# Reordering the numerator and denominator recurrences of the attention scan on the Vector engine, and moving the carry copy between sequence halves

A Trainium2 kernel in raw Bass, reviewed for correctness before it was run.

## The reference

~~~python
import numpy as np
import jax
import jax.numpy as jnp
def _softmax(x, axis=-1):
    return jax.nn.softmax(x, axis=axis)
def _gelu(x):
    return jax.nn.gelu(x, approximate=True)
def _silu(x):
    return jax.nn.silu(x)
def _sigmoid(x):
    return jax.nn.sigmoid(x)
def _layernorm(x, axis=-1, eps=1e-05):
    m = jnp.mean(x, axis=axis, keepdims=True)
    v = jnp.var(x, axis=axis, keepdims=True)
    return (x - m) / jnp.sqrt(v + eps)
def _scatter_add(tgt, idx, src, axis=0):
    return tgt.at[idx].add(src)
def _segment_sum(src, seg, n):
    return jax.ops.segment_sum(src, seg, n)
kernel_name = 'mk_seq_postln_d1_jaxref_r8_7a7bdb'
def setup_inputs(seed: int=0):
    np.random.seed(seed)
    _w = jnp.asarray
    def _L0_attn_setup():
        import jax, jax.numpy as jnp
        import numpy as np
        import math
        N_EMBD = 128
        N_LAYER = 24
        LAYER_ID = 12
        B, T = (8, 256)
        def _init_params():
            C = N_EMBD
            ratio_0_to_1 = LAYER_ID / (N_LAYER - 1)
            ratio_1_to_almost0 = 1.0 - LAYER_ID / N_LAYER
            h = np.arange(C, dtype=np.float64)
            decay_speed = -5.0 + 8.0 * (h / (C - 1)) ** (0.7 + 1.3 * ratio_0_to_1)
            zigzag = ((np.arange(C) + 1) % 3 - 1) * 0.5
            time_first = np.ones(C) * math.log(0.3) + zigzag
            xline = (np.arange(C, dtype=np.float64) / C).reshape(1, 1, C)
            time_mix_k = xline ** ratio_1_to_almost0
            time_mix_v = xline ** ratio_1_to_almost0 + 0.3 * ratio_0_to_1
            time_mix_r = xline ** (0.5 * ratio_1_to_almost0)
            f32 = lambda a: jnp.asarray(a, dtype=jnp.float32)
            return (f32(decay_speed), f32(time_first), f32(time_mix_k), f32(time_mix_v), f32(time_mix_r))
        def _wkv(w, u, k, v):
            kT = jnp.swapaxes(k, 0, 1)
            vT = jnp.swapaxes(v, 0, 1)
            def step(carry, kv_t):
                p, q, o = carry
                kt, vt = kv_t
                no = jnp.maximum(o, u + kt)
                A = jnp.exp(o - no)
                Bc = jnp.exp(u + kt - no)
                y = (A * p + Bc * vt) / (A * q + Bc)
                no2 = jnp.maximum(w + o, kt)
                A2 = jnp.exp(w + o - no2)
                B2 = jnp.exp(kt - no2)
                return ((A2 * p + B2 * vt, A2 * q + B2, no2), y)
            z = jnp.zeros(k.shape[::2], dtype=k.dtype)
            init = (z, z, jnp.full_like(z, -1e+38))
            _, yT = jax.lax.scan(step, init, (kT, vT))
            return jnp.swapaxes(yT, 0, 1)
        key = jax.random.key(seed)
        kx, kk, kv, kr, ko = jax.random.split(key, 5)
        C = N_EMBD
        scale = 1.0 / np.sqrt(C)
        time_decay, time_first, tmk, tmv, tmr = _init_params()
        return {'x': jax.random.normal(kx, (B, T, C), dtype=jnp.float32), 'time_decay': time_decay, 'time_first': time_first, 'time_mix_k': tmk, 'time_mix_v': tmv, 'time_mix_r': tmr, 'W_key': jax.random.uniform(kk, (C, C), jnp.float32, -scale, scale), 'W_value': jax.random.uniform(kv, (C, C), jnp.float32, -scale, scale), 'W_receptance': jax.random.uniform(kr, (C, C), jnp.float32, -scale, scale), 'W_output': jax.random.uniform(ko, (C, C), jnp.float32, -scale, scale)}
    _L0_attn_in = _L0_attn_setup()
    def _L0_ffn_setup():
        import jax, jax.numpy as jnp
        import numpy as np
        D = 128
        F = 4 * D
        E = 8
        NS = 2
        TOP_K = 2
        B, S = (2, 128)
        key = jax.random.key(seed)
        ks = jax.random.split(key, 7)
        w = 1.0 / np.sqrt(D)
        wf = 1.0 / np.sqrt(F)
        return {'x': jax.random.normal(ks[0], (B, S, D), jnp.float32), 'centroids': jax.random.normal(ks[1], (E, D), jnp.float32) * w, 'routing_bias': jnp.zeros((E,), jnp.float32), 'Wfc_r': jax.random.normal(ks[2], (E, F, D), jnp.float32) * w, 'Wproj_r': jax.random.normal(ks[3], (E, D, F), jnp.float32) * wf, 'Wfc_sh': jax.random.normal(ks[4], (NS, F, D), jnp.float32) * w, 'Wproj_sh': jax.random.normal(ks[5], (NS, D, F), jnp.float32) * wf}
    _L0_ffn_in = _L0_ffn_setup()
    _d = {'L0_attn_x': _L0_attn_in['x'], 'L0_attn_time_decay': _L0_attn_in['time_decay'], 'L0_attn_time_first': _L0_attn_in['time_first'], 'L0_attn_time_mix_k': _L0_attn_in['time_mix_k'], 'L0_attn_time_mix_v': _L0_attn_in['time_mix_v'], 'L0_attn_time_mix_r': _L0_attn_in['time_mix_r'], 'L0_attn_W_key': _L0_attn_in['W_key'], 'L0_attn_W_value': _L0_attn_in['W_value'], 'L0_attn_W_receptance': _L0_attn_in['W_receptance'], 'L0_attn_W_output': _L0_attn_in['W_output'], 'L0_ffn_centroids': _L0_ffn_in['centroids'], 'L0_ffn_routing_bias': _L0_ffn_in['routing_bias'], 'L0_ffn_Wfc_r': _L0_ffn_in['Wfc_r'], 'L0_ffn_Wproj_r': _L0_ffn_in['Wproj_r'], 'L0_ffn_Wfc_sh': _L0_ffn_in['Wfc_sh'], 'L0_ffn_Wproj_sh': _L0_ffn_in['Wproj_sh']}
    _x0 = _d['L0_attn_x']
    _d['L0_attn_x'] = jax.random.normal(jax.random.fold_in(jax.random.key(seed), 1), (4, 1024, 128), dtype=_x0.dtype)
    del _x0
    return _d
def reference(L0_attn_x, L0_attn_time_decay, L0_attn_time_first, L0_attn_time_mix_k, L0_attn_time_mix_v, L0_attn_time_mix_r, L0_attn_W_key, L0_attn_W_value, L0_attn_W_receptance, L0_attn_W_output, L0_ffn_centroids, L0_ffn_routing_bias, L0_ffn_Wfc_r, L0_ffn_Wproj_r, L0_ffn_Wfc_sh, L0_ffn_Wproj_sh):
    def _L0_attn_ref(x, time_decay, time_first, time_mix_k, time_mix_v, time_mix_r, W_key, W_value, W_receptance, W_output):
        import jax, jax.numpy as jnp
        import numpy as np
        import math
        N_EMBD = 128
        N_LAYER = 24
        LAYER_ID = 12
        B, T = (8, 256)
        def _init_params():
            C = N_EMBD
            ratio_0_to_1 = LAYER_ID / (N_LAYER - 1)
            ratio_1_to_almost0 = 1.0 - LAYER_ID / N_LAYER
            h = np.arange(C, dtype=np.float64)
            decay_speed = -5.0 + 8.0 * (h / (C - 1)) ** (0.7 + 1.3 * ratio_0_to_1)
            zigzag = ((np.arange(C) + 1) % 3 - 1) * 0.5
            time_first = np.ones(C) * math.log(0.3) + zigzag
            xline = (np.arange(C, dtype=np.float64) / C).reshape(1, 1, C)
            time_mix_k = xline ** ratio_1_to_almost0
            time_mix_v = xline ** ratio_1_to_almost0 + 0.3 * ratio_0_to_1
            time_mix_r = xline ** (0.5 * ratio_1_to_almost0)
            f32 = lambda a: jnp.asarray(a, dtype=jnp.float32)
            return (f32(decay_speed), f32(time_first), f32(time_mix_k), f32(time_mix_v), f32(time_mix_r))
        def _wkv(w, u, k, v):
            kT = jnp.swapaxes(k, 0, 1)
            vT = jnp.swapaxes(v, 0, 1)
            def step(carry, kv_t):
                p, q, o = carry
                kt, vt = kv_t
                no = jnp.maximum(o, u + kt)
                A = jnp.exp(o - no)
                Bc = jnp.exp(u + kt - no)
                y = (A * p + Bc * vt) / (A * q + Bc)
                no2 = jnp.maximum(w + o, kt)
                A2 = jnp.exp(w + o - no2)
                B2 = jnp.exp(kt - no2)
                return ((A2 * p + B2 * vt, A2 * q + B2, no2), y)
            z = jnp.zeros(k.shape[::2], dtype=k.dtype)
            init = (z, z, jnp.full_like(z, -1e+38))
            _, yT = jax.lax.scan(step, init, (kT, vT))
            return jnp.swapaxes(yT, 0, 1)
        xx = jnp.concatenate([jnp.zeros_like(x[:, :1]), x[:, :-1]], axis=1)
        xk = x * time_mix_k + xx * (1.0 - time_mix_k)
        xv = x * time_mix_v + xx * (1.0 - time_mix_v)
        xr = x * time_mix_r + xx * (1.0 - time_mix_r)
        k = jnp.einsum('btc,dc->btd', xk, W_key)
        v = jnp.einsum('btc,dc->btd', xv, W_value)
        r = jnp.einsum('btc,dc->btd', xr, W_receptance)
        sr = jax.nn.sigmoid(r)
        w = -jnp.exp(time_decay)
        wkv = _wkv(w, time_first, k, v)
        return jnp.einsum('btc,dc->btd', sr * wkv, W_output)
    def _L0_ffn_ref(x, centroids, routing_bias, Wfc_r, Wproj_r, Wfc_sh, Wproj_sh):
        import jax, jax.numpy as jnp
        import numpy as np
        D = 128
        F = 4 * D
        E = 8
        NS = 2
        TOP_K = 2
        B, S = (2, 128)
        raw = jnp.einsum('bsd,ed->bse', x, centroids)
        routing_scores = jax.nn.sigmoid(raw)
        balanced = jax.nn.sigmoid(raw + routing_bias)
        _, top_idx = jax.lax.top_k(balanced, TOP_K)
        gathered = jnp.take_along_axis(routing_scores, top_idx, axis=-1)
        top_w = jax.nn.softmax(gathered, axis=-1)
        combine = jnp.sum(jax.nn.one_hot(top_idx, E, dtype=x.dtype) * top_w[..., None], axis=-2)
        h_sh = jax.nn.gelu(jnp.einsum('bsd,nfd->bsnf', x, Wfc_sh), approximate=False)
        shared_out = jnp.einsum('bsnf,ndf->bsd', h_sh, Wproj_sh)
        h_r = jax.nn.gelu(jnp.einsum('bsd,efd->bsef', x, Wfc_r), approximate=False)
        expert_out = jnp.einsum('bsef,edf->bsed', h_r, Wproj_r)
        routed_out = jnp.einsum('bsed,bse->bsd', expert_out, combine)
        return x + shared_out + routed_out
    x = L0_attn_x
    x = _layernorm(x + _L0_attn_ref(x, L0_attn_time_decay, L0_attn_time_first, L0_attn_time_mix_k, L0_attn_time_mix_v, L0_attn_time_mix_r, L0_attn_W_key, L0_attn_W_value, L0_attn_W_receptance, L0_attn_W_output), axis=-1)
    x = _layernorm(x + _L0_ffn_ref(x, L0_ffn_centroids, L0_ffn_routing_bias, L0_ffn_Wfc_r, L0_ffn_Wproj_r, L0_ffn_Wfc_sh, L0_ffn_Wproj_sh), axis=-1)
    return x
_drawn_inputs = setup_inputs
def setup_inputs(seed=0):
    import zlib
    import numpy as np
    out = dict(_drawn_inputs(seed))
    spreads = {'L0_ffn_routing_bias': (0.0, 0.1)}
    factors = {'L0_attn_time_first': 2.888, 'L0_attn_time_mix_k': 2.853, 'L0_attn_time_mix_r': 4.188}
    for name, (base, spread) in spreads.items():
        noise = np.random.default_rng([zlib.crc32(name.encode()), seed]).standard_normal(out[name].shape)
        drawn = base * np.exp(spread * noise) if base else spread * noise
        out[name] = jnp.asarray(drawn.astype(out[name].dtype))
    for name, factor in factors.items():
        out[name] = (out[name] * factor).astype(out[name].dtype)
    return out
~~~

## The kernel before

This version passed the check below.

Parts that the change does not touch are left out, as marked.

~~~python
from contextlib import ExitStack
import numpy as np
import concourse.bass as bass
from concourse import mybir
ALU = mybir.AluOpType
ACT = mybir.ActivationFunctionType
AX_X = mybir.AxisListType.X
F32 = mybir.dt.float32
F16 = mybir.dt.float16
I32 = mybir.dt.int32
U32 = mybir.dt.uint32
P = 128
B, T, C = 4, 1024, 128
TOKENS = B * T
CH = 512
TILES = CH // P
CHUNKS = TOKENS // CH
HALVES = T // CH
NT = TOKENS // P
E = 8
NS = 2
TOP_K = 2
FF = 512
FC = FF // P
SF = NS * FC
UT = 256
UH = UT // P
CAP = TOKENS + UT
ROW = 2 * C + 2
DUMP = E * CAP
UNITS = (TOP_K * TOKENS + E * (UT - 1)) // UT
RING = 4
BODY = 2 * RING
assert (UNITS + 1) % BODY == 0
EXPERT_BITS = E.bit_length() - 1
EPS = 1e-5
RSQRT_LINKS = 8
SW = 64.0
SX = 64.0
SH = 16.0
K_ID, K_I8, K_EB, K_EN, K_IU, K_END = np.cumsum([0, P, TILES * E, E, E, UNITS]).tolist()
class Chunk:
    def __init__(self, half, par):
        self.half, self.par, self.n = half, par, half * 2 + par
class Unit:
    def __init__(self, g, j):
# ... lines 47 to 53 left out
FIRST_UNITS = [Unit(0, j) for j in range(1, BODY)]
LAST_UNIT = Unit((UNITS + 1) // BODY - 1, BODY - 1)
PASSES = (UNITS + 1) // BODY
LAST0, LAST1 = (Chunk(CHUNKS // 2 - 1, i) for i in range(2))
def build(nc, xT, w_att, vecs, w_sh, w_rt, cent, bias, kf, kh, kid, out):
    ctx = ExitStack()
    with ctx:
        def sb(name, shape, dt=F32):
            return ctx.enter_context(nc.sbuf_tensor(name, shape, dt))
        def sem(name):
            return ctx.enter_context(nc.semaphore(name))
        sorted_x = nc.dram_tensor("sorted_x", (DUMP + UT, ROW), F16, kind="Internal").ap()
        routed_y = nc.dram_tensor("routed_y", (TOKENS * TOP_K, C), F32, kind="Internal").ap()
# ... lines 67 to 89 left out
        xt = [sb(f"xt{i}", [P, CH + 1]) for i in range(2)]
        state = [sb(f"state{i}", [P, 3, CH + 1]) for i in range(2)]
        diff = sb("diff", [P, 2, CH])
        relu = sb("relu", [P, 2, 2, CH])
# ... lines 94 to 177 left out
        ps = ctx.enter_context(nc.psum_tensor("ps", [P, 8, 512], F32))
        K, V, R, ATT = (ps[:, i, :] for i in range(4))
        HID = [hid[i // 2][:, i % 2 * CH:(i % 2 + 1) * CH] for i in range(4)]
        TR = ps[:, 4, :].bitcast(F16).rearrange("p (s n) -> p s n", s=2)
        FCB = [ps[:, 5 + i, :] for i in range(2)]
        Y = ps[:, 7, :]
        LOGIT = ps[:, 3, 0:TILES * E]
        RANK = ps[:, 2, 64:64 + TILES * E]
        TOTAL = ps[:, 2, 128:128 + E]
        FCU = [ps[:, 2 * i:2 * i + 2, :].rearrange("p b n -> p (b n)") for i in range(2)]
        TRU = [ps[:, 4 + i, 0:UT].bitcast(F16).rearrange("p (s n) -> p s n", s=2) for i in range(2)]
        YU = [ps[:, 6 + i, 0:UH * C] for i in range(2)]
# ... lines 190 to 203 left out
        carried = sem("carried")
        sums_carried = sem("sums_carried")
        o_done, p_done, q_done = sem("o_done"), sem("p_done"), sem("q_done")
        diff_done = sem("diff_done")
        relu_done = sem("relu_done")
# ... lines 209 to 293 left out
        def _(sp):
            def load_chunk(c):
                first = isinstance(c.half, int) and c.half == 0
                if not first:
                    sp.wait_ge(att_ready, c.n - 1)
                src = xT[:, bass.ds(c.half, 1), c.par * CH:c.par * CH + CH + 1]
                sp.dma_start(xt[c.par][:, :], src.rearrange("p a n -> p (a n)")).then_inc(xt_in[c.par], 16)
                if not first:
# ... lines 302 to 344 left out
            for n in range(CHUNKS):
                if n < CHUNKS - 2:
                    sp.wait_ge(fin_done, (n + 1) * TILES)
                elif n == CHUNKS - 2:
                    sp.wait_ge(fin_done, (n + 1) * TILES - 1)
                    sp.wait_ge(fin_last, 1)
# ... lines 351 to 356 left out
        def _(pe):
# ... lines 358 to 434 left out
            def mix_k(c):
                pe.wait_ge(xt_in[c.par], c.half * 16 + 16)
                if not (isinstance(c.n, int) and c.n == 0):
                    pe.wait_ge(diff_done, c.n * 2)
# ... lines 439 to 522 left out
        def _(act):
# ... lines 524 to 539 left out
            def high_weights(c):
                act.wait_ge(stage_in[c.par], c.half * 16 + 16)
                nc.scalar.activation(rt_w[:, bass.ds(c.n, 1), 0, :].rearrange("p a n -> p (a n)"), stage[c.par][:, :],
                                     ACT.Copy, scale=SW).then_inc(w_high, 1)
# ... lines 544 to 569 left out
                if q is not None:
                    shared_gelu(q, 2)
                    shared_gelu(q, 3)
                if c is not None:
                    scaled_weights(c)
                if q is not None:
                    for f in range(4, SF - 2):
                        shared_gelu(q, f)
                for s in range(2):
                    if n is not None:
                        relus(n, s)
                    if q is not None:
                        shared_gelu(q, SF - 2 + s)
                if c is not None:
                    normalise(c)
                if n is not None:
                    act.wait_ge(relu_done, n.n * 2 + 2)
                    exps_state()
                    exps_out()
                if c is not None:
                    copy_turned(c)
                if n is not None:
                    gates(n)
            act.wait_ge(att_in, 32)
            nc.scalar.activation(decay[:, :], vec[:, 0:1], ACT.Exp).then_inc(decay_done, 1)
            first_relus(0)
            exps_state()
            first_relus(1)
            exps_out()
            gates(Chunk(0, 0))
            step(Chunk(0, 0), None, Chunk(0, 1))
            step(Chunk(0, 1), Chunk(0, 0), Chunk(1, 0))
            with act.Fori(1, CHUNKS // 2 - 1) as h:
                step(Chunk(h, 0), Chunk(h - 1, 1), Chunk(h, 1))
                step(Chunk(h, 1), Chunk(h, 0), Chunk(h + 1, 0))
            step(LAST0, Chunk(CHUNKS // 2 - 2, 1), LAST1)
            step(LAST1, LAST0, None)
            step(None, LAST1, None)
            act.wait_ge(gap_done, CHUNKS)
            nc.scalar.activation(gap_e[:, :], gap[:, :], ACT.Exp, scale=-1.0).then_inc(gapt_done, 1)
            def unit_xt(u):
                act.wait_ge(u_turned, u.n + 1)
                if not (isinstance(u.n, int) and u.n < 2):
                    act.wait_ge(u_fc, u.n * 2 - 2)
                nc.scalar.activation(x1t[u.buf % 2][:, :, 0:UT], TRU[u.buf % 2], ACT.Copy).then_inc(u_xt, 1)
            def unit_gelu(u):
                b = u.buf % 2
                for h in range(2):
                    part = slice(h * 2 * UT, (h + 1) * 2 * UT)
                    act.wait_ge(u_fc, u.n * 2 + 1 + h)
                    if not (isinstance(u.n, int) and u.n < 2):
                        act.wait_ge(u_hidl, u.n * 2 - 3 + h)
                    nc.scalar.activation(hid[b][:, part], FCU[b][:, part], ACT.Gelu, scale=1.0 / (SW * SX)).then_inc(u_hid, 1)
            def unit_y(u):
                act.wait_ge(u_y, u.n + 1)
                if not u.first:
                    act.wait_ge(y_out[u.buf], u.turn * (16 * UH))
                nc.scalar.activation(ys[u.buf][:, :, :], YU[u.buf % 2], ACT.Copy, scale=1.0 / (SW * SH)).then_inc(u_ys, 1)
            act.wait_ge(hid_done, CHUNKS * SF)
            act.wait_ge(proj_done, CHUNKS * SF)
            unit_xt(FIRST_UNITS[0])
            for u in FIRST_UNITS[1:]:
                unit_xt(u)
                unit_gelu(u.back(1))
                if u.n > 1:
                    unit_y(u.back(2))
            with act.Fori(1, PASSES) as g:
                for j in range(BODY):
                    u = Unit(g, j)
                    unit_xt(u)
                    unit_gelu(u.back(1))
                    unit_y(u.back(2))
            unit_gelu(LAST_UNIT)
            unit_y(LAST_UNIT.back(1))
            unit_y(LAST_UNIT)
            def roots(n):
                act.wait_ge(f_var, n + 1)
                nc.scalar.activation(root[:, :], var_e[:, :], ACT.Sqrt).then_inc(f_root, 1)
            def finish(n, i):
                act.wait_ge(f_norm, n * 2 + 2)
                k = n * 2 + i
                if k >= 4:
                    act.wait_ge(stored[k % 4], k // 4 * 16)
                for t in range(TILES - 1 if k == CHUNKS - 2 else TILES):
                    j = i * TILES + t
                    nc.scalar.activation(fin[k % 4][:, t, :], total[n][:, j, :], ACT.Identity,
                                         bias=f_shift[n % 2][:, j:j + 1], scale=f_rstd[n % 2][:, j:j + 1]).then_inc(fin_done, 1)
            roots(0)
            for n in range(CHUNKS // 2):
                finish(n, 0)
                if n < CHUNKS // 2 - 1:
                    finish(n, 1)
                    roots(n + 1)
        @block.vector
        def _(dve):
            v = nc.vector
            def per_tile(x):
                return x.rearrange("p (t e) -> p t e", e=E)
            def scan_max(c):
                S = state[c.par]
                if c.par == 1:
                    dve.wait_ge(o_done, c.n)
                    v.tensor_copy(S[:, 0, 0:1], state[0][:, 0, CH:CH + 1]).then_inc(carried, 1)
                    dve.wait_ge(carried, c.half + 1)
                dve.wait_ge(k_ready, c.n + 1)
                v.tensor_tensor_scan(S[:, 0, 1:CH + 1], w_row[:, :], K, S[:, 0, 0:1], ALU.add, ALU.max).then_inc(o_done, 1)
                dve.wait_ge(o_done, c.n + 1)
                v.scalar_tensor_tensor(out=diff[:, 0, :], in0=S[:, 0, 0:CH], scalar=neg_w[:, 0:1], in1=K,
                                       op0=ALU.add, op1=ALU.subtract).then_inc(diff_done, 1)
                v.scalar_tensor_tensor(out=diff[:, 1, :], in0=K, scalar=vec[:, 1:2], in1=S[:, 0, 0:CH],
                                       op0=ALU.add, op1=ALU.subtract).then_inc(diff_done, 1)
            def values_state(c):
                dve.wait_ge(v_ready, c.n + 1)
                dve.wait_ge(exp_state, c.n + 1)
                v.tensor_tensor(b2v[:, :], V, expd[:, 0, 0, :], ALU.mult).then_inc(b2v_done, 1)
            def values_out(c):
                dve.wait_ge(exp_out, c.n + 1)
                v.tensor_tensor(bv[:, :], V, expd[:, 1, 1, :], ALU.mult).then_inc(bv_done, 1)
            def scan_p(c):
                S = state[c.par]
                if c.par == 1:
                    dve.wait_ge(q_done, c.n)
                    v.tensor_copy(S[:, 1:3, 0:1], state[0][:, 1:3, CH:CH + 1]).then_inc(sums_carried, 1)
                    dve.wait_ge(sums_carried, c.half + 1)
                dve.wait_ge(b2v_done, c.n + 1)
                v.tensor_tensor_scan(S[:, 1, 1:CH + 1], expd[:, 1, 0, :], b2v[:, :], S[:, 1, 0:1], ALU.mult, ALU.add).then_inc(p_done, 1)
            def scan_q(c):
                S = state[c.par]
                v.tensor_tensor_scan(S[:, 2, 1:CH + 1], expd[:, 1, 0, :], expd[:, 0, 0, :], S[:, 2, 0:1], ALU.mult, ALU.add).then_inc(q_done, 1)
            def old_part(c):
                dve.wait_ge(q_done, c.n + 1)
                v.tensor_tensor(aq[:, :], state[c.par][:, 2, 0:CH], expd[:, 0, 1, :], ALU.mult).then_inc(aq_done, 1)
            def denominators(c):
                dve.wait_ge(aq_done, c.n + 1)
                v.tensor_tensor(den[:, :], aq[:, :], expd[:, 1, 1, :], ALU.add).then_inc(den_done, 1)
            def join(c):
                dve.wait_ge(gate_done, c.n + 1)
                dve.wait_ge(den_done, c.n + 1)
                v.scalar_tensor_tensor(out=both[:, :], in0=exp_r[:, :], scalar=1.0, in1=den[:, :],
                                       op0=ALU.add, op1=ALU.mult).then_inc(both_done, 1)
            def gated_out(c, q):
                dve.wait_ge(both_done, c.n + 1)
                for i in range(2):
                    half = slice(i * CH // 2, (i + 1) * CH // 2)
                    v.reciprocal(inverse[:, half], both[:, half]).then_inc(inverse_done, 1)
                    if i == 0:
                        dve.wait_ge(num_done, c.n + 1)
                    elif q is not None:
                        choose_max(q)
                    dve.wait_ge(inverse_done, c.n * 2 + i + 1)
                    v.tensor_tensor(gated[:, half], num[:, half], inverse[:, half], ALU.mult).then_inc(gated_done, 1)
            def moments(n, w, eps, bst_s, mv_s, var_s):
                dve.wait_ge(bst_s, n * w + w)
                v.tensor_tensor(ln_d[:, 0:w], bst[:, 0:w, 1], bst[:, 0:w, 4], ALU.subtract).then_inc(mv_s, 1)
                v.tensor_tensor(ln_s[:, 0:w], bst[:, 0:w, 2], bst[:, 0:w, 5], ALU.add).then_inc(mv_s, 1)
                v.tensor_tensor(ln_m[:, 0:w], bst[:, 0:w, 1], bst[:, 0:w, 4], ALU.add).then_inc(mv_s, 1)
                dve.wait_ge(mv_s, n * 5 + 1)
                v.tensor_tensor(ln_q[:, 0:w], ln_d[:, 0:w], ln_d[:, 0:w], ALU.mult).then_inc(mv_s, 1)
                dve.wait_ge(mv_s, n * 5 + 2)
                v.tensor_scalar(ln_e[:, 0:w], ln_s[:, 0:w], 1.0 / C, eps, ALU.mult, ALU.add).then_inc(mv_s, 1)
                dve.wait_ge(mv_s, n * 5 + 5)
                v.scalar_tensor_tensor(out=var_e[:, 0:w], in0=ln_q[:, 0:w], scalar=0.25, in1=ln_e[:, 0:w],
                                       op0=ALU.mult, op1=ALU.add).then_inc(var_s, 1)
            def rsqrt(c, rs_s, norm_s, between):
                done = [0]
                def link(ins):
                    ins.then_inc(rs_s, 1)
                    if done[0] < len(between):
                        between[done[0]]()
                    done[0] += 1
                    dve.wait_ge(rs_s, c.n * RSQRT_LINKS + done[0])
                dve.wait_ge(var_done, c.n + 1)
                link(v.tensor_scalar(root[:, 0:TILES].bitcast(I32), var_e[:, 0:TILES].bitcast(I32), -0.5, float(0x5f3759df),
                                     ALU.mult, ALU.add))
                y, var, square, part = (x[:, 0:TILES] for x in (root, var_e, rs_a, rs_b))
                link(v.tensor_tensor(square, y, y, ALU.mult))
                link(v.scalar_tensor_tensor(out=part, in0=square, scalar=-0.5, in1=var, op0=ALU.mult, op1=ALU.mult))
                link(v.scalar_tensor_tensor(out=y, in0=part, scalar=1.5, in1=y, op0=ALU.add, op1=ALU.mult))
                link(v.tensor_tensor(square, y, y, ALU.mult))
                link(v.tensor_tensor(part, square, var, ALU.mult))
                link(v.tensor_scalar(square, part, 0.375, -1.25, ALU.mult, ALU.add))
                link(v.tensor_tensor(square, square, part, ALU.mult))
                last = v.scalar_tensor_tensor(out=rstd[:, 0:TILES], in0=square, scalar=1.875, in1=y, op0=ALU.add, op1=ALU.mult)
                last.then_inc(norm_s, 1)
                dve.wait_ge(norm_s, c.n * 2 + 1)
                v.scalar_tensor_tensor(out=shift[:, 0:TILES], in0=ln_m[:, 0:TILES], scalar=-0.5, in1=rstd[:, 0:TILES],
                                       op0=ALU.mult, op1=ALU.mult).then_inc(norm_s, 1)
            def norm_stats(c):
                dve.wait_ge(att_ready, c.n + 1)
                for t in range(TILES):
                    v.bn_stats(bst[:, t, :], ATT[:, t * P:(t + 1) * P]).then_inc(bst_done, 1)
                moments(c.n, TILES, EPS, bst_done, mv_done, var_done)
            def split_rows(c):
                for i in range(2):
                    half = slice(i * TILES // 2, (i + 1) * TILES // 2)
                    x = x1[c.par][:, half, :]
                    dve.wait_ge(x1_done, c.n * TILES + half.stop)
                    if i == 0 and not (isinstance(c.half, int) and c.half == 0):
                        dve.wait_ge(scattered[c.par], c.half * (TILES * TOP_K * 16))
                    v.tensor_scalar(rows[c.par][:, half, 0:C], x, SX, None, ALU.mult).then_inc(high_done, 1)
                    dve.wait_ge(high_done, c.n * 2 + i + 1)
                    v.scalar_tensor_tensor(out=rows[c.par][:, half, C:2 * C], in0=x, scalar=SX, in1=rows[c.par][:, half, 0:C],
                                           op0=ALU.mult, op1=ALU.subtract).then_inc(rows_done, 1)
            def take_logits(c):
                dve.wait_ge(logit_ready, c.n + 1)
                v.tensor_scalar(logits[:, 0, :], LOGIT, 1.0 / (SW * SX), None, ALU.mult).then_inc(logits_done, 1)
                v.scalar_tensor_tensor(out=logits[:, 1, :], in0=LOGIT, scalar=1.0 / (SW * SX), in1=bias_row[:, :],
                                       op0=ALU.mult, op1=ALU.add).then_inc(logits_done, 1)
            def choose(c):
                dve.wait_ge(expl_done, c.n + 1)
                v.tensor_scalar(exps_1[:, :, :], exps_l[:, :, :], 1.0, None, ALU.add).then_inc(exp1_done, 1)
                dve.wait_ge(exp1_done, c.n + 1)
                v.reciprocal(scores[:, :, :], exps_1[:, :, :]).then_inc(scores_done, 1)
                dve.wait_ge(scores_done, c.n + 1)
            def choose_max(c):
                for t in range(TILES):
                    v.max(top[:, t, :], scores[:, 1, t * E:(t + 1) * E]).then_inc(top_done, 1)
                dve.wait_ge(top_done, c.n * TILES + TILES)
            def choose_index(c):
                for t in range(TILES):
                    v.max_index(top_i[:, t, :], top[:, t, :], scores[:, 1, t * E:(t + 1) * E]).then_inc(topi_done, 1)
            def top_floats(c):
                dve.wait_ge(topi_done, c.n * TILES + TILES)
                v.tensor_copy(top_f[:, :, :].rearrange("p k t -> p t k"), top_i[:, :, 0:TOP_K]).then_inc(topf_done, 1)
            def one_hots(c):
                dve.wait_ge(topf_done, c.n + 1)
                for k in range(TOP_K):
                    v.tensor_tensor(per_tile(hot[:, k, :]), per_tile(iota8),
                                    top_f[:, k, :].unsqueeze(2).to_broadcast([P, TILES, E]), ALU.is_equal).then_inc(hot_done, 1)
            def either(c):
                dve.wait_ge(hot_done, c.n * 2 + 2)
                v.tensor_tensor(chosen[:, :], hot[:, 0, :], hot[:, 1, :], ALU.add).then_inc(chosen_done, 1)
            def gaps(c):
                v.tensor_tensor(hot_s[:, :, :], hot[:, :, :],
                                scores[:, 0:1, :].to_broadcast([P, TOP_K, TILES * E]), ALU.mult).then_inc(hots_done, 1)
                dve.wait_ge(hots_done, c.n + 1)
                v.tensor_reduce(got[:, :, :], hot_s[:, :, :].rearrange("p k (t e) -> p k t e", e=E), AX_X, ALU.add).then_inc(got_done, 1)
                dve.wait_ge(got_done, c.n + 1)
                v.tensor_tensor(gap[:, bass.ds(c.n * TILES, TILES)], got[:, 0, :], got[:, 1, :], ALU.subtract).then_inc(gap_done, 1)
            def slot_steps(c):
                def add_taken():
                    dve.wait_ge(rank_ready, c.n + 1)
                    if not (isinstance(c.n, int) and c.n == 0):
                        dve.wait_ge(taken_done, c.n)
                    v.tensor_tensor(per_tile(slot_e[:, :]), per_tile(RANK), taken[:, :].unsqueeze(1).to_broadcast([P, TILES, E]),
                                    ALU.add).then_inc(slote_done, 1)
                def take():
                    dve.wait_ge(slote_done, c.n + 1)
                    v.tensor_tensor(taken[:, :], TOTAL, taken[:, :], ALU.add).then_inc(taken_done, 1)
                def pick():
                    v.tensor_tensor(hot_r[:, :, :], hot[:, :, :],
                                    slot_e[:, :].unsqueeze(1).to_broadcast([P, TOP_K, TILES * E]), ALU.mult).then_inc(hotr_done, 1)
                def reduce():
                    dve.wait_ge(hotr_done, c.n + 1)
                    v.tensor_reduce(slot_f[:, :, :], hot_r[:, :, :].rearrange("p k (t e) -> p k t e", e=E), AX_X, ALU.add).then_inc(slotf_done, 1)
                def to_int():
                    dve.wait_ge(slotf_done, c.n + 1)
                    v.tensor_copy(slot[c.par][:, :, :], slot_f[:, :, :]).then_inc(slot_done, 1)
                return [add_taken, take, pick, reduce, to_int]
            def add_shared(c):
                dve.wait_ge(proj_done, c.n * SF + SF)
                v.scalar_tensor_tensor(out=base[:, bass.ds(c.n * TILES, TILES), :], in0=Y.rearrange("p (t d) -> p t d", d=C),
                                       scalar=0.5, in1=x1[c.par][:, :, :],
                                       op0=ALU.mult, op1=ALU.add).then_inc(base_done, 1)
            def step(c, q, n):
                if n is not None and q is not None:
                    dve.wait_ge(relu_done, n.n * 2)
                    scan_max(n)
                if c is not None:
                    values_state(c)
                if c is not None and q is not None:
                    values_out(c)
                if q is not None:
                    take_logits(q)
                if c is not None:
                    scan_p(c)
                if q is not None:
                    choose(q)
                if c is not None:
                    scan_q(c)
                if c is not None and q is None:
                    values_out(c)
                if q is not None and c is None:
                    choose_max(q)
                if c is not None:
                    old_part(c)
                    denominators(c)
                    join(c)
                    gated_out(c, q)
                if q is not None:
                    choose_index(q)
                    top_floats(q)
                    one_hots(q)
                    either(q)
                if n is not None and q is None:
                    scan_max(n)
                steps = slot_steps(q) if q is not None else []
                if c is not None:
                    norm_stats(c)
                    rsqrt(c, rs_step, norm_done, steps)
                else:
                    for s in steps:
                        s()
                if q is None:
                    low_shared()
                if q is not None:
                    gaps(q)
                if c is not None:
                    split_rows(c)
                if q is not None and c is None:
                    units_table()
                if q is not None:
                    add_shared(q)
            def low_shared():
                v.scalar_tensor_tensor(out=sh_w[:, 1, :], in0=sh_raw[:, 0, :], scalar=SW, in1=sh_w[:, 0, :],
                                       op0=ALU.mult, op1=ALU.subtract).then_inc(prep, 1)
            def units_table():
                tab = [0]
                def link(ins):
                    ins.then_inc(table, 1)
                    tab[0] += 1
                    dve.wait_ge(table, tab[0])
                dve.wait_ge(taken_done, CHUNKS)
                v.tensor_copy(end_row[:, :], taken[:, :]).then_inc(ends_ready, 1)
                dve.wait_ge(scattered[0], CHUNKS // 2 * (TILES * TOP_K * 16))
                v.tensor_copy(rows[0][:, :, 0:2 * C], rows[1][:, :, 0:2 * C]).then_inc(copy_done, 1)
                link(v.tensor_tensor(cnt_f[:, :], taken[:, :], consts[:, K_EN:K_EN + E], ALU.add))
                link(v.tensor_copy(cnt_i[:, :], cnt_f[:, :]))
                link(v.tensor_scalar(tile_i[:, :], cnt_i[:, :], UT.bit_length() - 1, None, ALU.logical_shift_right))
                link(v.tensor_copy(tile_f[:, :], tile_i[:, :]))
                link(v.tensor_tensor_scan(cum[:, :], ones8[:, :], tile_f[:, :], 0.0, ALU.mult, ALU.add))
                cum_b = cum[:, :].unsqueeze(1).to_broadcast([P, UNITS, E])
                link(v.tensor_tensor(past[:, :, :], iota_u.unsqueeze(2).to_broadcast([P, UNITS, E]), cum_b, ALU.is_ge))
                link(v.tensor_reduce(unit_e[:, :], past[:, :, :], AX_X, ALU.add))
                link(v.tensor_tensor(past_c[:, :, :], past[:, :, :], cum_b, ALU.mult))
                link(v.tensor_reduce(unit_s[:, :], past_c[:, :, :], AX_X, ALU.max))
                link(v.tensor_tensor(unit_j[:, :], iota_u, unit_s[:, :], ALU.subtract))
                link(v.tensor_scalar(unit_r[:, :], unit_e[:, :], float(CAP), None, ALU.mult))
                link(v.scalar_tensor_tensor(out=unit_r2[:, :], in0=unit_j[:, :], scalar=float(UT), in1=unit_r[:, :],
                                            op0=ALU.mult, op1=ALU.add))
                link(v.tensor_scalar(unit_row[:, :], unit_r2[:, :], float(DUMP), None, ALU.min))
                link(v.memset(unit_w[:, UNITS:UNITS + 2 * RING], 0.0))
                link(v.tensor_scalar(unit_w[:, 0:UNITS], unit_e[:, :], float(E - 1), None, ALU.min))
                link(v.scalar_tensor_tensor(out=code2[:, :], in0=unit_w[:, 1:UNITS + 2 * RING - 1], scalar=float(E),
                                            in1=unit_w[:, 0:UNITS + 2 * RING - 2], op0=ALU.mult, op1=ALU.add))
                link(v.scalar_tensor_tensor(out=code4[:, :], in0=code2[:, 2:UNITS + RING + 2], scalar=float(E ** 2),
                                            in1=code2[:, 0:UNITS + RING], op0=ALU.mult, op1=ALU.add))
                link(v.scalar_tensor_tensor(out=codes[:, :, 0], in0=unit_w[:, RING:UNITS + RING], scalar=float(E ** RING),
                                            in1=code4[:, 0:UNITS], op0=ALU.mult, op1=ALU.add))
                v.scalar_tensor_tensor(out=codes[:, :, 1], in0=unit_w[:, 2 * RING:UNITS + 2 * RING], scalar=float(E ** RING),
                                       in1=code4[:, RING:UNITS + RING], op0=ALU.mult, op1=ALU.add).then_inc(table_ready, 1)
            count = [0]
            def counted(ins):
                ins.then_inc(prep, 1)
                count[0] += 1
            counted(v.memset(w_row[:, :], 0.0))
            counted(v.memset(state[0][:, 0, 0:1], -1e38))
            counted(v.memset(state[0][:, 1:3, 0:1], 0.0))
            counted(v.memset(ones8[:, :], 1.0))
            dve.wait_ge(att_in, 32)
            counted(v.tensor_scalar(one_minus[:, :], vec[:, 2:5], -1.0, 1.0, ALU.mult, ALU.add))
            dve.wait_ge(prep, count[0])
            for i in range(3):
                counted(v.tensor_scalar(att_w[:, i, 0, :], att_raw[:, i, :], vec[:, 2 + i:3 + i], None, ALU.mult))
                counted(v.tensor_scalar(att_w[:, i, 1, :], att_raw[:, i, :], one_minus[:, i:i + 1], None, ALU.mult))
                if i == 0:
                    assert count[0] == PREP_K
            assert count[0] == PREP_MIX
            dve.wait_ge(decay_done, 1)
            counted(v.tensor_scalar(neg_w[:, :], decay[:, :], -1.0, None, ALU.mult))
            dve.wait_ge(prep, count[0])
            counted(v.tensor_scalar(w_row[:, :], w_row[:, :], neg_w[:, 0:1], None, ALU.add))
            dve.wait_ge(prep, count[0])
            scan_max(Chunk(0, 0))
            dve.wait_ge(consts_in, 48)
            dve.wait_ge(shared_in, 48)
            counted(v.tensor_copy(taken[:, :], consts[:, K_EB:K_EB + E]))
            counted(v.tensor_scalar(cent_w[:, 0, :], cent_raw[:, :], SW, None, ALU.mult))
            counted(v.tensor_scalar(sh_w[:, 0, :], sh_raw[:, 0, :], SW, None, ALU.mult))
            dve.wait_ge(prep, count[0])
            counted(v.scalar_tensor_tensor(out=cent_w[:, 1, :], in0=cent_raw[:, :], scalar=SW, in1=cent_w[:, 0, :],
                                           op0=ALU.mult, op1=ALU.subtract))
            assert count[0] == PREP_ALL - 1, count[0]
            step(Chunk(0, 0), None, Chunk(0, 1))
            step(Chunk(0, 1), Chunk(0, 0), Chunk(1, 0))
            with dve.Fori(1, CHUNKS // 2 - 1) as h:
                step(Chunk(h, 0), Chunk(h - 1, 1), Chunk(h, 1))
                step(Chunk(h, 1), Chunk(h, 0), Chunk(h + 1, 0))
            step(LAST0, Chunk(CHUNKS // 2 - 2, 1), LAST1)
            step(LAST1, LAST0, None)
            step(None, LAST1, None)
            dve.wait_ge(gapt_done, 1)
            v.tensor_scalar(gap_1[:, :], gap_e[:, :], 1.0, None, ALU.add).then_inc(mix_step, 1)
            dve.wait_ge(mix_step, 1)
            v.reciprocal(gap_r[:, :], gap_1[:, :]).then_inc(mix_step, 1)
            dve.wait_ge(mix_step, 2)
            v.tensor_scalar(mix[:, 0, :], gap_r[:, :], 0.5, None, ALU.mult).then_inc(mix_done, 1)
            v.tensor_scalar(mix[:, 1, :], gap_r[:, :], -0.5, 0.5, ALU.mult, ALU.add).then_inc(mix_done, 1)
            def unit_split(u):
                b = u.buf % 2
                for h in range(2):
                    part = slice(h * 2 * UT, (h + 1) * 2 * UT)
                    dve.wait_ge(u_hid, u.n * 2 + 1 + h)
                    if h == 0 and not (isinstance(u.n, int) and u.n < 2):
                        dve.wait_ge(u_y, u.n - 1)
                    v.tensor_scalar(hid_h[b][:, part], hid[b][:, part], SH, None, ALU.mult).then_inc(u_hidh, 1)
                    dve.wait_ge(u_hidh, u.n * 2 + 1 + h)
                    v.scalar_tensor_tensor(out=hid_l[b][:, part], in0=hid[b][:, part], scalar=SH, in1=hid_h[b][:, part],
                                           op0=ALU.mult, op1=ALU.subtract).then_inc(u_hidl, 1)
            for u in FIRST_UNITS:
# ... lines 980 to 1048 left out
        def _(pool):
# ... lines 1050 to 1052 left out
            def numerator_a(c):
                pool.wait_ge(p_done, c.n + 1)
                pool.wait_ge(exp_out, c.n + 1)
                g_.tensor_tensor(ap_[:, :], expd[:, 0, 1, :], state[c.par][:, 1, 0:CH], ALU.mult).then_inc(ap_done, 1)
            def numerator_b(c):
                pool.wait_ge(ap_done, c.n + 1)
# ... lines 1059 to 1066 left out
            def result_rows(c, k, src):
                if k == 0:
                    pool.wait_ge(rows_done, c.n * 2 + 2)
                    pool.wait_ge(slot_done, c.n + 1)
                    if not (isinstance(c.half, int) and c.half == 0):
                        pool.wait_ge(scattered[c.par], c.half * (TILES * TOP_K * 16))
                elif src == c.par:
                    pool.wait_ge(scattered[c.par], c.half * (TILES * TOP_K * 16) + TILES * 16)
                else:
                    pool.wait_ge(copy_done, 1)
# ... lines 1077 to 1144 left out
PREP_K, PREP_MIX, PREP_ALL = 7, 11, 18
def kernel(**inputs):
# ... lines 1147 to 1167 left out
    kf[:, K_I8:K_I8 + TILES * E] = _np.tile(_np.arange(E), TILES)
# ... lines 1169 to 1176 left out
    for name, arr in dict(xT=xT, w_att=w_att, vecs=vecs, w_sh=w_sh, w_rt=w_rt, cent=cent, bias=bias, kf=kf, kh=kh, kid=kid).items():
        arr = _np.ascontiguousarray(arr)
        arrays[f"in_{name}"] = arr
        args.append(nc.dram_tensor(f"in_{name}", arr.shape, _mybir.dt.from_np(arr.dtype), kind="ExternalInput").ap())
    args.append(nc.dram_tensor("out_0", (B, T, C), _mybir.dt.float32, kind="ExternalOutput").ap())
# ... lines 1182 to 1185 left out
~~~

## The change

The WKV recurrence runs two multiply-add scans per chunk, one for the weighted values (row 1 of `state`) and one for the weights (row 2). This version runs the weight scan first, because it needs only the exponentials and not `b2v`. The denominator work in `old_part` can then find its input finished sooner. The two-row carry from the first half of a sequence to the second moves into `scan_q`, with a wait on each scan of the previous chunk, and the branch around `choose_max` is folded into one `if`/`elif`.

~~~diff
--- before.py
+++ after.py
@@ -686,16 +686,17 @@
                 dve.wait_ge(exp_out, c.n + 1)
                 v.tensor_tensor(bv[:, :], V, expd[:, 1, 1, :], ALU.mult).then_inc(bv_done, 1)
             def scan_p(c):
                 S = state[c.par]
-                if c.par == 1:
-                    dve.wait_ge(q_done, c.n)
-                    v.tensor_copy(S[:, 1:3, 0:1], state[0][:, 1:3, CH:CH + 1]).then_inc(sums_carried, 1)
-                    dve.wait_ge(sums_carried, c.half + 1)
                 dve.wait_ge(b2v_done, c.n + 1)
                 v.tensor_tensor_scan(S[:, 1, 1:CH + 1], expd[:, 1, 0, :], b2v[:, :], S[:, 1, 0:1], ALU.mult, ALU.add).then_inc(p_done, 1)
             def scan_q(c):
                 S = state[c.par]
+                if c.par == 1:
+                    dve.wait_ge(q_done, c.n)
+                    dve.wait_ge(p_done, c.n)
+                    v.tensor_copy(S[:, 1:3, 0:1], state[0][:, 1:3, CH:CH + 1]).then_inc(sums_carried, 1)
+                    dve.wait_ge(sums_carried, c.half + 1)
                 v.tensor_tensor_scan(S[:, 2, 1:CH + 1], expd[:, 1, 0, :], expd[:, 0, 0, :], S[:, 2, 0:1], ALU.mult, ALU.add).then_inc(q_done, 1)
             def old_part(c):
                 dve.wait_ge(q_done, c.n + 1)
                 v.tensor_tensor(aq[:, :], state[c.par][:, 2, 0:CH], expd[:, 0, 1, :], ALU.mult).then_inc(aq_done, 1)
@@ -841,22 +842,21 @@
                     values_out(c)
                 if q is not None:
                     take_logits(q)
                 if c is not None:
-                    scan_p(c)
+                    scan_q(c)
                 if q is not None:
                     choose(q)
                 if c is not None:
-                    scan_q(c)
-                if c is not None and q is None:
-                    values_out(c)
-                if q is not None and c is None:
-                    choose_max(q)
-                if c is not None:
+                    scan_p(c)
+                    if q is None:
+                        values_out(c)
                     old_part(c)
                     denominators(c)
                     join(c)
                     gated_out(c, q)
+                elif q is not None:
+                    choose_max(q)
                 if q is not None:
                     choose_index(q)
                     top_floats(q)
                     one_hots(q)
~~~

## The check

The check is the build for the chip, then a run in the instruction-level simulator with its race detector on. The run must end, and the outputs must be finite and agree with the reference within bounds. The ways it can end:

A. it passes
B. a data race: two accesses to the same memory (SBUF, PSUM or DRAM) that nothing orders, a PSUM bank conflict among them
C. a semaphore race: a wait that different increments can meet, or an increment or clear that is not ordered with a wait and can change what the wait sees
D. deadlock or hang: instructions wait on each other for ever, whether the build finds the cycle, the simulator stops, or the run times out
E. NaN or inf turns up in an output or on the way
F. wrong values: finite, but they differ from the reference by more than the check allows
G. a read of memory that was never written or still holds another tile's data, or an access out of bounds
H. the build refuses the kernel: no space, an operand or instruction that the hardware rules do not allow, or a check of the builder such as low-precision accumulation
I. the chip stops the program with an error

## The review, before the run

`Chunk.n` is `half * 2 + par`, `half` is the batch row and `par` the half of its sequence. Only `par == 1` takes a carry. `par == 0` always starts from column 0 of `state[0]`, which is set once by memset.

**Carry, read side (least trusted place).** `v.tensor_copy(S[:, 1:3, 0:1], state[0][:, 1:3, CH:CH + 1])` reads the last column of both scans of chunk n-1.
- It now follows `dve.wait_ge(q_done, c.n)` and `dve.wait_ge(p_done, c.n)`. For Chunk(0,1) both want 1; for Chunk(3,1) both want 7. Each semaphore gets one increment per chunk, so the counts are exact.
- The second wait is needed, because `q_done` no longer comes after the p scan. It is present.
- Neither wait asks for the current chunk's own scan, so the engine does not wait on itself.

**Carry, write side.** Column 0 of `state[1]` was last read for chunk n-2, by both scans, `old_part` and Pool's `numerator_a`.
- `gated_out` of chunk n-1 waited `num_done`, and Pool's numerators run in order, so the Pool read is finished.
- `old_part` and the q scan are closed by the waits on `aq_done` and `q_done`.

**Carry, consumers.** `sums_carried` rises once per batch row and the wait is `c.half + 1`. `scan_q` waits it before scanning. `scan_p` comes later on the same queue, so its `S[:, 1, 0:1]` is covered. Pool reads row 1 including column 0 only after `p_done` at c.n+1, which follows the copy.

**Inputs of the early q scan.** It reads `expd[:, 1, 0, :]` and `expd[:, 0, 0, :]`. `values_state(c)` already waited `exp_state` at c.n+1 on this queue, in every step with a `c`. The b2v wait moved with the p scan, its only user.

**Overwriting `expd`.** The Scalar engine calls `exps_state()` for the next chunk after `normalise(c)`. That body is not shown, but it must use the rstd and shift that follow `gated_out(c)`. The q scan completes before `old_part` (`q_done`), and the p scan before `num_done`. Both reads therefore end before the next write.

**Overwriting state rows.**
- For `par == 0`, the old last column was read by the carry copy of the previous batch row, closed by `sums_carried`.
- Rows 1 and 2 were also read by Pool and `old_part`, closed by `num_done` and `aq_done`.
- `b2v` is rewritten only after the earlier `num_done`, which implies its p scan ended.

**Deadlock.** `p_done(c)` now sits behind `choose(q)`, which waits `expl_done` at q.n+1.
- The logits it needs come from `take_logits(q)`, issued before either scan.
- A cycle would need the Scalar engine's logit exponential of q to depend on Pool passing `numerator_a(c)`. The visible users of Pool's numerators lead only to `gated_out(c)`, which already stood behind `choose(q)`.
- The Pool and Scalar step bodies are partly hidden, so a small doubt remains.
- `q_done` only moves earlier relative to `choose`.

**Branches.**
- With c and q both present, `choose_max` still runs inside `gated_out`.
- With only q, the `elif` runs it once.
- With only c, `values_out` still precedes `old_part`.
- All semaphore totals are unchanged.

**First step.** Chunk(0,0) reads zeros from `state[0][:, 1:3, 0:1]`. The `prep` waits cover that memset, so nothing is read unwritten.

**Build, PSUM and numerics.** Shapes, operands and partitions are the same. `c.n` was already used as a register-based wait value inside `Fori`. No PSUM access is added, and V is read by the same two multiplications. Each scan does the same arithmetic on the same inputs.

Chances: A 93%, B 2%, C 1%, D 2%, E 0.5%, F 0.5%, G 0.5%, H 0.5%, I 0%.

Forecast: A

## The result

The version passed the check.

## An earlier try

An earlier version of this change read memory that it had not written, or went out of bounds:

~~~text
RuntimeError: Attempt to read data for sbuf tensor state1 (id: 27) accessed memory that's uninitialized
~~~

From that version to this one:

~~~diff
--- before.py
+++ after.py
@@ -681,26 +681,27 @@
             def values_state(c):
                 dve.wait_ge(v_ready, c.n + 1)
                 dve.wait_ge(exp_state, c.n + 1)
                 v.tensor_tensor(b2v[:, :], V, expd[:, 0, 0, :], ALU.mult).then_inc(b2v_done, 1)
             def values_out(c):
                 dve.wait_ge(exp_out, c.n + 1)
                 v.tensor_tensor(bv[:, :], V, expd[:, 1, 1, :], ALU.mult).then_inc(bv_done, 1)
             def scan_p(c):
                 S = state[c.par]
-                if c.par == 1:
-                    dve.wait_ge(q_done, c.n)
-                    v.tensor_copy(S[:, 1:3, 0:1], state[0][:, 1:3, CH:CH + 1]).then_inc(sums_carried, 1)
-                    dve.wait_ge(sums_carried, c.half + 1)
                 dve.wait_ge(b2v_done, c.n + 1)
                 v.tensor_tensor_scan(S[:, 1, 1:CH + 1], expd[:, 1, 0, :], b2v[:, :], S[:, 1, 0:1], ALU.mult, ALU.add).then_inc(p_done, 1)
             def scan_q(c):
                 S = state[c.par]
+                if c.par == 1:
+                    dve.wait_ge(q_done, c.n)
+                    dve.wait_ge(p_done, c.n)
+                    v.tensor_copy(S[:, 1:3, 0:1], state[0][:, 1:3, CH:CH + 1]).then_inc(sums_carried, 1)
+                    dve.wait_ge(sums_carried, c.half + 1)
                 v.tensor_tensor_scan(S[:, 2, 1:CH + 1], expd[:, 1, 0, :], expd[:, 0, 0, :], S[:, 2, 0:1], ALU.mult, ALU.add).then_inc(q_done, 1)
             def old_part(c):
                 dve.wait_ge(q_done, c.n + 1)
                 v.tensor_tensor(aq[:, :], state[c.par][:, 2, 0:CH], expd[:, 0, 1, :], ALU.mult).then_inc(aq_done, 1)
             def denominators(c):
                 dve.wait_ge(aq_done, c.n + 1)
                 v.tensor_tensor(den[:, :], aq[:, :], expd[:, 1, 1, :], ALU.add).then_inc(den_done, 1)
             def join(c):
                 dve.wait_ge(gate_done, c.n + 1)
~~~

## Which parts matter

Each of these was run through the same check:

- the change without its part at lines 690 to 693 (from `if c.par == 1:`) of the kernel before: failed with a data race ("RaceCondition: Single-core race (core 0) / READ(state1) without proper synchronization with prior op WRITE(state1) which is DVE instruction #72, but this READ is only synchronized with DVE instructions through #71. / Prior Instruction I-4672 : DVE TensorCopy wait:S[q_done]>=1 out=[dt.float32@state1_set+513:[[1539, 128], [513, 2]]] in=[dt.float32@state0_set+1025:[[1539, 128], [513, 2]]]  update:S[sums_carried]++1")
- the change without its part at lines 698 to 698 (from `v.tensor_tensor_scan(S[:, 2, 1:CH + 1], expd[:, 1, 0, :], expd[:, 0, 0`) of the kernel before: read memory that it had not written, or went out of bounds ("RuntimeError: Attempt to read data for sbuf tensor state1 (id: 27) accessed memory that's uninitialized")
- the change without its part at lines 845 to 845 (from `scan_p(c)`) of the kernel before: failed with a data race ("RaceCondition: Single-core race (core 0) / WRITE(state0) without proper synchronization with prior op WRITE(state0) which is DVE instruction #22, but this WRITE is only synchronized with DVE instructions through #21. / Prior Instruction I-4576 : DVE TensorScalarPtr wait:S[b2v_done]>=1 out=[dt.float32@state0_set+514:[[1539, 128], [1, 512]]] in=[dt.float32@expd_set+1024:[[2048, 128], [1, 512]], dt.float32@state0_set+513:[[1539, 128], [1, 1]], dt.float32@b2v_set:[[512, 128], [1, 512]]] op0=AluOpType.mult reverse0=False op1=AluOpType.add reverse1=False apply")

## Why

Four places carry the risk. Batch row h gives chunks 2h and 2h+1, and only the second takes a carry.

**The carry must land before the first scan that uses it.** The step now runs `scan_q(c)` first, and that scan starts from `S[:, 2, 0:1]`. The copy fills column 0 of rows 1 and 2. It now stands at the head of `scan_q`, followed by `dve.wait_ge(sums_carried, c.half + 1)`. It still occupies the first scan slot of the step, as before. The p scan comes later on the same queue, so the same wait covers `S[:, 1, 0:1]`.

The earlier try decides this place. It had the new call order with the copy still in `scan_p`, so the q scan of Chunk(0,1) read column 0 of row 2 before any write, and the run stopped on uninitialised `state1`. The run with the copy in neither function stopped with the same message. In the earlier try, on later batch rows the stale column would have held the previous row's carry, which is finite and wrong (not run).

**There must be exactly one copy per batch row.** `sums_carried` rises 1, 2, 3, 4 over the four batch rows, and the waits are 1 to 4. With the old copy kept in `scan_p` as well, the semaphore rises twice per row. For Chunk(0,1) the second wait asks for 1, which the first copy has already given. The following read of `state1` is then not ordered after the second copy. The run reported this race. The prior instruction it names is a copy waiting on `q_done` at 1, which fits c.n = 1 and the `scan_p` copy.

**The source column must be final.** The copy reads the last column of both rows of chunk n-1 after `dve.wait_ge(q_done, c.n)` and `dve.wait_ge(p_done, c.n)`. Before the change, the wait on `q_done` stood for both scans, because the q scan came after the p scan on the same queue. With the order reversed it says nothing about the p scan.

The added wait closes that directly. A second path exists: `gated_out` of chunk n-1 waits `num_done`, and Pool's `numerator_a` waits `p_done`. Some of the lines that link them are left out. Whether the check would pass without the new `p_done` wait was not run.

**Each scan must run once, on inputs that stay put.**
- `values_state(c)` waits `exp_state` before either scan, so the early q scan has its `expd` operands.
- `old_part` still waits `q_done` at c.n + 1.
- `b2v` is rewritten only after `gated_out` of the previous chunk, and so after `num_done`.
- The run that kept `scan_p(c)` in the first slot called the p scan twice and the q scan never. The second write of `state0` row 1 had nothing to order it after the first, because `b2v_done` at 1 was already met. That run shows the two calls must be swapped together; it says nothing about which order is better.

The p scan now stands behind `choose(q)` and its `expl_done` wait. The passing run shows that no cycle forms, though parts of the Scalar and Pool streams are left out. Folding the branch keeps `values_out` before `old_part` and runs `choose_max` once in each step that has a `q`.

No run shows whether the reordering saves time.

## On a chip

Nothing shown is a run on a chip, so timing and any gain there are open. The Trainium skill's page "VectorE: DVE Perf Modes" says a Vector instruction can read stale data from the instruction just before it without a semaphore; by the code, the carry is guarded against that by the `sums_carried` wait.

## The review in hindsight

The forecast was right. The deciding step was under "Carry, consumers": "`scan_q` waits it before scanning. `scan_p` comes later on the same queue, so its `S[:, 1, 0:1]` is covered." The earlier try failed at exactly this place, with the copy still in the function that had become the second scan.

The counts of one copy per batch row against `c.half + 1` were also checked. The run with two copies shows that this count matters.

One statement goes too far: "The second wait is needed, because `q_done` no longer comes after the p scan." The review itself later says the earlier `num_done` "implies its p scan ended", and `gated_out` of chunk n-1 waits `num_done` before the copy of chunk n is reached. By that argument the wait may be redundant. No run removed it alone, so the statement should have gone no further than that the wait makes the order direct. The forecast does not depend on it.

## What to carry to other kernels

When two steps that share one initialising copy swap places, move the copy, with its waits, to the head of whichever now runs first, and check that the old one is gone. A duplicate copy that raises the same semaphore can let its own wait be met by the first copy, which the detector reported here as a race. When a wait on the later of two instructions stood for both, look again at what it covers once their order is reversed.
